# A change to a kernel

A Trainium2 kernel in raw Bass. Each change is traced through the code before it is run; then its result is given, and at the end why.

## The inputs

The reference program's inputs, by name, type and shape:

~~~text
x: float32 [3125, 64]
src: int32 [53125]
dst: int32 [53125]
edge_attr_3: float32 [53125, 3]
edge_weight: float32 [53125]
L1_gnn_eps: float32 [1]
L2_gnn_W_node: float32 [3, 64, 64]
L2_gnn_W_e1: float32 [3, 3, 64]
L2_gnn_b_e1: float32 [3, 64]
L2_gnn_W_e2: float32 [3, 64, 64]
L2_gnn_b_e2: float32 [3, 64]
L2_gnn_Wa1: float32 [3, 131, 64]
L2_gnn_ba1: float32 [3, 64]
L2_gnn_Wa2: float32 [3, 64, 1]
L2_gnn_ba2: float32 [3, 1]
L2_gnn_bias: float32 [3, 64]
L2_gnn_ln_g: float32 [3, 64]
L2_gnn_ln_b: float32 [3, 64]
L3_gnn_theta_forward: float32 [3, 64, 64]
L3_gnn_theta_backward: float32 [3, 64, 64]
~~~

## The kernel

This version passes the check below. Parts that the changes do not touch are left out, as marked.

~~~python
from contextlib import ExitStack, contextmanager
import concourse.bass as bass
from concourse import mybir
ALU = mybir.AluOpType
ACT = mybir.ActivationFunctionType
AX = mybir.AxisListType
F32 = mybir.dt.float32
BF16 = mybir.dt.bfloat16
I32 = mybir.dt.int32
U32 = mybir.dt.uint32
P = 128
D = 64
@contextmanager
def semaphore(nc, name):
    handle = nc.alloc_semaphore(name=name)
    yield handle
    nc.gpsimd.sem_clear(handle)
    nc.release_semaphore(handle)
def since(engine, sem, value):
    if not isinstance(value, int) or value > 0:
        engine.wait_ge(sem, value)
def rounds(engine, count, body, ahead=1):
    for i in range(ahead):
        body(i)
    with engine.Fori(ahead, count) as i:
        body(i)
# ... lines 27 to 30 left out
        self.blocks = -(-n_nodes // P)
# ... lines 32 to 39 left out
        tiles = n_edges // P + self.buckets
        self.tiles = -(-tiles // self.body) * self.body
        self.rec = 8
        self.dst_tiles = n_edges // P + self.blocks
        assert self.dst_tiles % self.body == 0
        self.split = 32
        self.split_used = 22
        self.ring = 5
        assert self.blocks % self.ring == 0
        self.hops = 10
        self.layers = 3
        self.keep = 0.9
# ... lines 52 to 54 left out
        self.div_mul, self.div_shift = 1311, 15
        assert all(q * self.div_mul >> self.div_shift == q // self.blocks for q in range(self.buckets + 1))
def edges_in(nc, g, S):
    R, NG, B = S.group_rows, S.groups, S.blocks
    with ExitStack() as ctx:
        sb = lambda name, shape, dt: ctx.enter_context(nc.sbuf_tensor(name, shape, dt))
        sem = lambda name: ctx.enter_context(semaphore(nc, name))
# ... lines 62 to 64 left out
        blk_i = [sb("src_blk_i", [R, NG * P], I32), sb("dst_blk_i", [R, NG * P], I32)]
# ... lines 66 to 71 left out
        turned = ctx.enter_context(nc.psum_tensor("turned", [P, 8, 512], F32))
        padded = sem("padded")
        s_in = sem("edges_landed")
        own = sem("split_steps")
        split = sem("rows_split")
# ... lines 77 to 80 left out
        block = ctx.enter_context(nc.Block())
        last = NG - 1
# ... lines 83 to 101 left out
        def _(pool):
            nc.gpsimd.memset(fill[:, :], -1.0).then_inc(filled, 1)
# ... lines 104 to 145 left out
        block = ctx.enter_context(nc.Block())
        @block.gpsimd
        def _(pool):
            nc.gpsimd.iota(g.iota_free[:, :], pattern=[[1, P]], base=0, channel_multiplier=0,
                           allow_small_or_imprecise_dtypes=True).then_inc(made, 1)
            nc.gpsimd.iota(g.iota_part[:, :], pattern=[[0, 1]], base=0, channel_multiplier=1,
                           allow_small_or_imprecise_dtypes=True).then_inc(made, 1)
# ... lines 153 to 160 left out
    B, T = S.blocks, S.in_tiles
# ... lines 162 to 164 left out
        sb = lambda name, shape, dt: ctx.enter_context(nc.sbuf_tensor(name, shape, dt))
        sem = lambda name: ctx.enter_context(semaphore(nc, name))
        dst_hot = sb("dst_hot", [P, T, B], BF16)
# ... lines 168 to 173 left out
        first = sb("first_tile", [B, B], F32)
        end = sb("end_tile", [B, B], F32)
# ... lines 176 to 184 left out
        hot = sem("one_hots")
        counted = sem("tiles_counted")
        copied = sem("counts_copied")
        own = sem("count_steps")
# ... lines 189 to 195 left out
        block = ctx.enter_context(nc.Block())
# ... lines 197 to 214 left out
            def step(ins):
                steps[0] += 1
                ins.then_inc(own, 1)
                dve.wait_ge(own, steps[0])
# ... lines 219 to 272 left out
def tile_tables(nc, g, S):
    B, NT, ND = S.blocks, S.tiles, S.dst_tiles
    NC = -(-(NT + 2) // P)
    with ExitStack() as ctx:
        sb = lambda name, shape, dt: ctx.enter_context(nc.sbuf_tensor(name, shape, dt))
        sem = lambda name: ctx.enter_context(semaphore(nc, name))
        firsts = sb("firsts", [P, B * B + 1], F32)
        le = sb("begun", [P, B * B + 1], F32)
        num = sb("tile_num", [P, NC], F32)
        cnt = sb("buckets_begun", [P, NC], F32)
        bucket = sb("bucket_row", [P, NC * P], F32)
        q_i = sb("q_i", [1, 2, NT], I32)
        d_firsts = sb("dst_firsts_sb", [1, B + 1], F32)
# ... lines 286 to 291 stand in the diff
        own = sem("table_steps")
        cnt_ready = sem("buckets_found")
        bucket_back = sem("bucket_row_landed")
        turned = sem("bucket_row_stored")
        block = ctx.enter_context(nc.Block())
        @block.gpsimd
        def _(pool):
            nc.gpsimd.iota(num[:, :], pattern=[[P, NC]], base=0, channel_multiplier=1,
                           allow_small_or_imprecise_dtypes=True).then_inc(numbered, 1)
            nc.gpsimd.iota(d_num[:, :], pattern=[[1, ND]], base=0, channel_multiplier=0,
                           allow_small_or_imprecise_dtypes=True).then_inc(numbered, 1)
        @block.sync
        def _(sp):
            sp.dma_start(firsts[:, :], g.first_tiles[:].unsqueeze(0).broadcast_to([P, B * B + 1])).then_inc(landed, 16)
            sp.dma_start(d_firsts[:, :], g.dst_firsts[:].unsqueeze(0)).then_inc(landed, 16)
# ... lines 307 to 309 left out
            sp.wait_ge(turned, 16)
            sp.dma_start(bucket[:, :], g.bucket_of[:].unsqueeze(0).broadcast_to([P, NC * P])).then_inc(bucket_back, 16)
        @block.vector
        def _(dve):
            steps = [0]
            def step(ins):
                steps[0] += 1
                ins.then_inc(own, 1)
                dve.wait_ge(own, steps[0])
            dve.wait_ge(landed, 32)
            dve.wait_ge(numbered, 2)
            for c in range(NC):
                ins = nc.vector.tensor_scalar(le[:, :], firsts[:, :], num[:, c:c + 1], 0.0, ALU.is_le, ALU.add,
                                              accum_out=cnt[:, c:c + 1])
# ... lines 324 to 329 stand in the diff
            step(nc.vector.tensor_scalar(g.dst_tab[:, :], d_cnt[:, :], -1.0, None, ALU.add))
            dve.wait_ge(bucket_back, 16)
            step(nc.vector.memset(g.same[:, :], 0.0))
# ... lines 333 to 340 left out
            tab = g.tab
# ... lines 342 to 351 left out
def slot_edges(nc, g, S):
    B, T, CH = S.blocks, S.in_tiles, S.rank_half
    C2 = 2 * CH
    NCH = T // C2
    with ExitStack() as ctx:
        sb = lambda name, shape, dt: ctx.enter_context(nc.sbuf_tensor(name, shape, dt))
        sem = lambda name: ctx.enter_context(semaphore(nc, name))
# ... lines 359 to 374 left out
        look_ps = ctx.enter_context(nc.psum_tensor("look_ps", [P, 4, 512], F32))
        shift_ps = ctx.enter_context(nc.psum_tensor("shift_ps", [P, 4, 512], F32))
        spread_free = sem("spread_free")
        landed = [sem("even_chunk_landed"), sem("odd_chunk_landed")]
# ... lines 379 to 381 left out
        own = sem("slot_steps")
# ... lines 383 to 386 left out
        block = ctx.enter_context(nc.Block())
        NS = 12
# ... lines 389 to 420 left out
                    def step(ins):
                        steps[0] += 1
                        ins.then_inc(own, 1)
                        dve.wait_ge(own, q * NS + steps[0])
# ... lines 425 to 483 left out
        landed = ctx.enter_context(semaphore(nc, "slots_landed"))
        block = ctx.enter_context(nc.Block())
        @block.sync
        def _(sp):
            sp.dma_start(g.recs[:, :, :].rearrange("p t f -> p (t f)"),
                         g.slots[:, :].rearrange("(p t) f -> p (t f)", p=P)).then_inc(landed, 16)
            sp.wait_ge(landed, 16)
# ... lines 491 to 506 left out
def numbers(nc, engine, ap, top):
    _, values = nc.values_load_multi_w_load_instructions(
        ap, engines=[engine], min_val=0, max_val=top,
        skip_runtime_bounds_check_because="stage 3 makes the row from counts of buckets, all of them in this range")
    return values
def build_matrices(nc, g, S):
    B, NT, U = S.blocks, S.tiles, S.body
    H = U // 2
    with ExitStack() as ctx:
# ... lines 516 to 530 stand in the diff
        rec_stage = sb("rec_stage", [P, C2, S.rec])
        index_stage = sb("index_stage", [P, C2], U32)
        copied = sem("records_staged")
        begun = sem("chunk_begun")
        block = ctx.enter_context(nc.Block())
        @block.gpsimd
        def _(pool):
# ... lines 538 to 582 stand in the diff
            top = (B + U - 1) * P
            with sp.Fori(0, NT // U) as i:
                for h in range(2):
                    blk_a, blk_b, row_c, row_w = (
                        numbers(nc, mybir.EngineType.SP, g.tab[0:1, f, bass.ds(i * U + h * H, H)], m)
                        for f, m in ((0, B), (1, B), (2, top), (3, top)))
# ... lines 589 to 598 stand in the diff
        landed = ctx.enter_context(semaphore(nc, "x_landed"))
        block = ctx.enter_context(nc.Block())
        full = (S.blocks - 1) * P
        @block.vector
        def _(dve):
            nc.vector.memset(g.x[:, S.blocks - 1, :], 0.0).then_inc(zero, 1)
        @block.sync
        def _(sp):
            sp.wait_ge(zero, 1)
            sp.dma_start(g.x[:, 0:S.blocks - 1, :], g.x_in[0:full, :].rearrange("(b p) d -> p b d", p=P)).then_inc(landed, 16)
            sp.dma_start(g.x[0:S.last_rows, S.blocks - 1, :], g.x_in[full:S.n, :]).then_inc(landed, 16)
            sp.wait_ge(landed, 32)
def spread(ap, n):
    return ap.unsqueeze(2).broadcast_to([ap.shape[0], ap.shape[1], n])
def degree_scales(nc, g, S):
    B = S.blocks
    with ExitStack() as ctx:
        sb = lambda name, shape, dt=F32: ctx.enter_context(nc.sbuf_tensor(name, shape, dt))
        sem = lambda name: ctx.enter_context(semaphore(nc, name))
        clipped = sb("clipped", [P, 3, B])
        root = sb("root", [P, 3, B])
        inv = sb("inverse_root", [P, 3, B])
# ... lines 621 to 626 stand in the diff
        def _(act):
            act.wait_ge(clip_ready, 1)
            nc.scalar.activation(root[:, :, :], clipped[:, :, :], ACT.Sqrt).then_inc(root_ready, 1)
        @block.vector
        def _(dve):
            steps = [0]
            def step(ins):
                steps[0] += 1
                ins.then_inc(own, 1)
                dve.wait_ge(own, steps[0])
# ... lines 637 to 643 left out
            clip.then_inc(clip_ready, 1)
            dve.wait_ge(root_ready, 1)
            step(nc.vector.reciprocal(inv[:, :, :], root[:, :, :]))
# ... lines 647 to 667 stand in the diff
        def _(sp):
            with sp.Fori(0, repeats) as r:
                for p in range(NP):
                    with sp.Fori(0, B // RING) as i:
                        for s in range(RING):
                            n = (r * NP + p) * B + i * RING + s
                            sp.wait_ge(free, n + 1)
# ... lines 675 to 680 stand in the diff
                    with pe.Fori(0, B // RING) as i:
                        for s in range(RING):
                            n = (r * NP + p) * B + i * RING + s
                            pe.wait_ge(landed[s], (r * NP + p) * (16 * B // RING) + i * 16 + 16)
                            pe.wait_ge(free, n + 1)
                            if s == 0:
                                pe.wait_ge(free, (r * NP + p) * B + RING)
# ... lines 688 to 726 stand in the diff
        sb = lambda n, shape, dt=F32: ctx.enter_context(nc.sbuf_tensor(f"{name}_{n}", shape, dt))
        sem = lambda n: ctx.enter_context(semaphore(nc, f"{name}_{n}"))
# ... lines 729 to 731 left out
        inv = sb("inv", [P, B])
        sq = sb("squares", [P, B, D])
        own = sem("steps")
        var_ready = sem("variance_ready")
        root_ready = sem("root_ready")
        block = ctx.enter_context(nc.Block())
        @block.scalar
        def _(act):
            act.wait_ge(var_ready, 1)
            nc.scalar.activation(root[:, :], var[:, :], ACT.Sqrt).then_inc(root_ready, 1)
        @block.vector
        def _(dve):
            steps = [0]
            def step(ins):
                steps[0] += 1
                ins.then_inc(own, 1)
                dve.wait_ge(own, steps[0])
# ... lines 749 to 761 left out
def first_layers(nc, g, S):
    B = S.blocks
# ... lines 764 to 779 stand in the diff
                sp.dma_start(eps1[:, :], g.eps1_in[:].unsqueeze(0).broadcast_to([P, 1])).then_inc(landed, 16)
            @block.vector
            def _(dve):
# ... lines 783 to 792 stand in the diff
    N = ND // G
    with ExitStack() as ctx:
        sb = lambda name, shape, dt=F32: ctx.enter_context(nc.sbuf_tensor(name, shape, dt))
        sem = lambda name: ctx.enter_context(semaphore(nc, name))
        recs = sb("dst_recs", [P, ND, R])
        left = sb("attr_left", [P, ND, 3])
        parts = sb("split_records", [P, ND, F], BF16)
# ... lines 800 to 805 left out
        ps = ctx.enter_context(nc.psum_tensor("records_ps", [P, 2, 512], F32))
        ps_b = ctx.enter_context(nc.psum_tensor("split_ps", [P, 2, 1024], BF16))
        landed = sem("dst_records_landed")
        own = sem("split_steps")
        copied = sem("records_copied")
        tr = sem("records_transposed")
        ready = sem("turned_ready")
        ready_b = sem("split_turned_ready")
        stored = [sem("even_turned_stored"), sem("odd_turned_stored")]
        block = ctx.enter_context(nc.Block())
# ... lines 816 to 833 left out
            def step(ins):
                steps[0] += 1
                ins.then_inc(own, 1)
                dve.wait_ge(own, steps[0])
# ... lines 838 to 876 left out
    B = S.blocks
    CH = [(c, min(4, B - c)) for c in range(0, B, 4)]
    with ExitStack() as ctx:
        sb = lambda name, shape, dt=F32: ctx.enter_context(nc.sbuf_tensor(f"l{l}_{name}", shape, dt))
        sem = lambda name: ctx.enter_context(semaphore(nc, f"l{l}_{name}"))
# ... lines 882 to 885 left out
        left = sb("left", [P, B, D])
# ... lines 887 to 890 left out
        ps = lambda name: ctx.enter_context(nc.psum_tensor(f"l{l}_{name}", [P, 2, 512], F32))
        t_ps, x_ps, n_ps = ps("turn_ps"), ps("hx_ps"), ps("table_ps")
        landed = sem("weights_landed")
        e1_landed = sem("edge_weights_landed")
        zeroed = sem("weights_zeroed")
        turned = sem("h_turned")
# ... lines 897 to 899 left out
        tab = sem("table_ready")
        tab_sb = sem("table_copied")
        tab_out = sem("table_stored")
        own = sem("node_steps")
        split_w = sem("edge_weights_split")
        placed = sem("edge_weights_placed")
        block = ctx.enter_context(nc.Block())
        @block.gpsimd
        def _(pool):
            nc.gpsimd.memset(g.w_edge[:, :], 0.0).then_inc(zeroed, 1)
# ... lines 910 to 964 left out
            def step(ins):
                steps[0] += 1
                ins.then_inc(own, 1)
                dve.wait_ge(own, steps[0])
# ... lines 969 to 997 left out
        def _(act):
            for c, (m0, k) in enumerate(CH):
                act.wait_ge(hx, c + 1)
                nc.scalar.copy(hx_t[:, m0 * P:(m0 + k) * P], x_ps[0:D, c % 2, 0:k * P]).then_inc(hx_sb, 1)
def edge_layer(nc, g, S, l):
    B, ND = S.blocks, S.dst_tiles
    H = 4
    K1 = S.split_used
    with ExitStack() as ctx:
        sb = lambda name, shape, dt=F32: ctx.enter_context(nc.sbuf_tensor(f"l{l}_{name}", shape, dt))
        sem = lambda name: ctx.enter_context(semaphore(nc, f"l{l}_{name}"))
        ps = lambda name, k: ctx.enter_context(nc.psum_tensor(f"l{l}_{name}", [P, k, 512], F32))
        split = sb("split", [K1, 2, H * P], BF16)
# ... lines 1011 to 1024 left out
        landed = [sem("even_rows_landed"), sem("odd_rows_landed")]
        gather_done = g.gather_done[l]
        indexed = sem("gather_index_ready")
        begun = sem("gather_begun")
# ... lines 1029 to 1034 left out
        weighed = sem("scores_weighed")
# ... lines 1036 to 1040 left out
        added = sem("sums_added")
        block = ctx.enter_context(nc.Block())
# ... lines 1043 to 1052 left out
            def pair(i):
                half(i * 2, 0)
                half(i * 2 + 1, 1)
# ... lines 1056 to 1141 left out
            def pair(i):
                relu(i * 2 + 2, 0)
                message(i * 2 + 1, 1)
                relu(i * 2 + 3, 1)
                message(i * 2 + 2, 0)
# ... lines 1147 to 1198 left out
        sem = lambda name: ctx.enter_context(semaphore(nc, f"l{l}_{name}"))
        back_ps = ctx.enter_context(nc.psum_tensor(f"l{l}_back_ps", [P, 4, 512], F32))
        turned = sem("sums_turned")
        block = ctx.enter_context(nc.Block())
        @block.tensor
        def _(pe):
            for m in range(B):
                nc.tensor.transpose(back_ps[:, m // 8, m % 8 * D:(m % 8 + 1) * D], g.sums_t[:, m, :], g.ident[0:D, 0:D]).then_inc(turned, 1)
        @block.vector
        def _(dve):
            for k in range(-(-B // 8)):
                m0, m1 = k * 8, min(B, k * 8 + 8)
                dve.wait_ge(turned, m1)
                nc.vector.tensor_copy(g.sums[:, m0:m1, :].rearrange("p b d -> p (b d)"), back_ps[:, k, 0:(m1 - m0) * D])
def attention_layers(nc, g, S):
    B, NT = S.blocks, S.tiles
    every = lambda row: row[:, :].unsqueeze(1).broadcast_to([P, B, D])
    with ExitStack() as ctx:
        sb = lambda name, shape, dt=F32: ctx.enter_context(nc.sbuf_tensor(name, shape, dt))
# ... lines 1218 to 1223 left out
        g.sums_t = sb("sums_turned", [D, B + 1, P])
        g.sums = sb("sums", [P, B, D])
# ... lines 1226 to 1235 left out
            def _(dve):
                nc.vector.tensor_copy(g.h[:, :, :], g.x[:, :, :])
                nc.vector.tensor_copy(g.select[:, :], g.ident[0:S.split_used, 0:1].broadcast_to([S.split_used, P]))
# ... lines 1239 to 1253 left out
def last_layer(nc, g, S):
    B = S.blocks
    K = 3
    with ExitStack() as ctx:
        sb = lambda name, shape, dt=F32: ctx.enter_context(nc.sbuf_tensor(name, shape, dt))
        w_inv2 = sb("w_inv_squared", [P, B])
        scaled = [sb("scaled_even", [P, B, D]), sb("scaled_odd", [P, B, D])]
        hop = [g.x] + [sb(f"hop_{k}", [P, B, D]) for k in (1, 2, 3)]
        with nc.Block() as block:
            @block.vector
            def _(dve):
                nc.vector.tensor_tensor(w_inv2[:, :], g.w_inv[:, :], g.w_inv[:, :], ALU.mult)
                nc.vector.tensor_tensor(scaled[0][:, :, :], g.x[:, :, :], spread(g.w_inv[:, :], D), ALU.mult)
        def finish(p, m, product):
            nc.vector.tensor_scalar(node(hop[p + 1], m), product, node_scale(g.w_inv, m), None, ALU.mult)
            return nc.vector.tensor_scalar(node(scaled[1 - p % 2], m), product, node_scale(w_inv2, m), None, ALU.mult)
        sweeps(nc, g, S, "normed", g.weights, 1, [(scaled[p % 2], scaled[1 - p % 2]) for p in range(K)], finish)
        with ExitStack() as ctx2:
# ... lines 1272 to 1275 left out
            t_ps = ctx2.enter_context(nc.psum_tensor("hop_turn_ps", [P, 2, 512], F32))
            o_ps = ctx2.enter_context(nc.psum_tensor("theta_ps", [P, 2, 512], F32))
# ... lines 1278 to 1281 left out
            def _(sp):
                for w, src in ((0, g.theta_f), (1, g.theta_b)):
                    sp.dma_start(theta[:, w, :, :], src[:, :, :].rearrange("k i o -> i k o")).then_inc(landed, 16)
# ... lines 1285 to 1313 left out
            def _(dve):
                for m in range(B):
                    dve.wait_ge(done, m + 1)
                    nc.vector.tensor_tensor(z[:, m, :], o_ps[:, m % 2, 0:D], g.x[:, m, :], ALU.add).then_inc(read, 1)
        layer_norm(nc, g, S, "norm3", scaled[0], g.x)
def store_features(nc, g, S):
    full = (S.blocks - 1) * P
    with semaphore(nc, "out_stored") as stored, nc.Block() as block:
        @block.sync
        def _(sp):
            sp.dma_start(g.out[0:full, :].rearrange("(b p) d -> p b d", p=P), g.x[:, 0:S.blocks - 1, :]).then_inc(stored, 16)
            sp.dma_start(g.out[full:S.n, :], g.x[0:S.last_rows, S.blocks - 1, :]).then_inc(stored, 16)
            sp.wait_ge(stored, 32)
class Arrays:
    pass
def graph_network(nc, x, src, dst, edge_attr_3, edge_weight, L1_gnn_eps, L2_gnn_W_node, L2_gnn_W_e1, L2_gnn_b_e1,
# ... lines 1330 to 1339 left out
    S = Shapes(x.shape[0], src.shape[0])
    B, T, NT = S.blocks, S.in_tiles, S.tiles
# ... lines 1342 to 1346 left out
    g.counts = dram("counts", [(B + S.body) * P, (B + 1) * P])
    g.weights = dram("weights", [(B + S.body) * P, (B + 1) * P])
# ... lines 1349 to 1354 left out
    with ExitStack() as ctx:
        sb = lambda name, shape, dt=F32: ctx.enter_context(nc.sbuf_tensor(name, shape, dt))
        g.ident = sb("ident", [P, P])
        g.iota_free = sb("iota_free", [P, P])
        g.iota_part = sb("iota_part", [P, 1])
# ... lines 1360 to 1369 stand in the diff
            g.rec = sb1("rec", [P, T, S.rec])
            g.src_blk = sb1("src_blk", [P, T])
# ... lines 1372 to 1375 left out
            with ExitStack() as ctx2:
                g.src_hot = ctx2.enter_context(nc.sbuf_tensor("src_hot", [P, T, B], BF16))
                g.start = ctx2.enter_context(nc.sbuf_tensor("start", [B, T + 1, B], F32))
# ... lines 1379 to 1388 stand in the diff
        first_layers(nc, g, S)
        attention_layers(nc, g, S)
# ... lines 1391 to 1395 left out
def kernel(**inputs):
# ... lines 1397 to 1405 left out
    shape = inputs["x"].shape
# ... lines 1407 to 1410 left out
~~~

## The check

Each version is built for the chip and then run in the instruction-level simulator with its race detector on. The run must end, and the outputs must be finite and agree with the reference within bounds. A version can fail by a data race, a semaphore race, a deadlock, NaN or inf, wrong values, a read of memory that it has not written, or a refusal by the build. The simulator fills memory that was never written with NaN and refuses most reads of bytes that still belong to an earlier tile.

## Change 1, to the kernel above

~~~diff
--- before.py
+++ after.py
@@ -286,6 +286,7 @@
         d_num = sb("dst_tile_num", [1, ND], F32)
         d_begun = sb("dst_begun", [1, ND, B + 1], F32)
         d_cnt = sb("dst_cnt", [1, ND], F32)
+        blk_i = sb("tile_blk_i", [P, 2, NC], I32)
         q_f = sb("q_f", [1, 6, NT], F32)
         landed = sem("firsts_landed")
         numbered = sem("tiles_numbered")
@@ -324,6 +325,13 @@
                 if c < NC - 1:
                     step(ins)
             ins.then_inc(cnt_ready, 1)
+            dve.wait_ge(cnt_ready, 1)
+            src_blk, dst_blk = g.tile_blk[:, 0, :], g.tile_blk[:, 1, :]
+            step(nc.vector.tensor_scalar(src_blk, cnt[:, :], -1.0, None, ALU.add))
+            step(nc.vector.tensor_scalar(blk_i[:, 0, :], src_blk, float(S.div_mul), None, ALU.mult))
+            step(nc.vector.tensor_scalar(blk_i[:, 1, :], blk_i[:, 0, :], S.div_shift, None, ALU.arith_shift_right))
+            step(nc.vector.tensor_copy(dst_blk, blk_i[:, 1, :]))
+            step(nc.vector.scalar_tensor_tensor(out=src_blk, in0=dst_blk, scalar=-float(B), in1=src_blk, op0=ALU.mult, op1=ALU.add))
             step(nc.vector.tensor_tensor(d_begun[:, :, :], d_firsts[:, :].unsqueeze(1).broadcast_to([1, ND, B + 1]),
                                          d_num[:, :].unsqueeze(2).broadcast_to([1, ND, B + 1]), ALU.is_le))
             step(nc.vector.tensor_reduce(d_cnt[:, :], d_begun[:, :, :], AX.X, ALU.add))
@@ -516,15 +524,15 @@
         sb = lambda name, shape, dt=F32: ctx.enter_context(nc.sbuf_tensor(name, shape, dt))
         sem = lambda name: ctx.enter_context(semaphore(nc, name))
         src_hot = sb("src_hot_e", [P, U, P])
-        dst_hot = sb("dst_hot_e", [P, U, P])
-        wsrc_hot = sb("wsrc_hot_e", [P, U, P])
-        one_w = sb("weight_and_one", [P, U, 2])
-        done = sb("block_done", [P, U, 2 * P])
+        dst_hot = sb("dst_hot_e", [P, U, P + 2])
+        wsrc_hot = sb("wsrc_hot_e", [P, U, P + 1])
+        done = sb("block_done", [P, U, 2, P])
         ps = ctx.enter_context(nc.psum_tensor("block_ps", [P, U, 512], F32))
         hot = sem("hots_ready")
+        weighed = sem("weights_on_hot")
         mult = sem("blocks_multiplied")
         ready = sem("blocks_ready")
-        degs = sem("degrees_added")
+        summed = sem("sums_taken")
         zero = sem("sums_zeroed")
         out = [sem(f"block_out_{s}") for s in range(U)]
         C2 = 2 * S.rank_half
@@ -538,45 +546,70 @@
             send_by_dst(nc, g, S, pool, C2, rec_stage, index_stage, g.sent, copied, begun)
         @block.vector
         def _(dve):
-            nc.vector.memset(done[:, U - 1, :], 0.0).then_inc(zero, 1)
-            nc.vector.memset(g.deg[:, :, :], 0.0).then_inc(zero, 1)
+            nc.vector.memset(done[:, U - 1, :, :], 0.0).then_inc(zero, 1)
+            nc.vector.memset(wsrc_hot[:, :, P:P + 1], 1.0).then_inc(zero, 1)
             dve.wait_ge(zero, 2)
+            def make(i, h):
+                four = slice(h * H, (h + 1) * H)
+                tiles = bass.ds(i * U + h * H, H)
+                rec = lambda f: g.recs[:, tiles, f].unsqueeze(2).broadcast_to([P, H, P])
+                io = g.iota_free[:, :].unsqueeze(1).broadcast_to([P, H, P])
+                since(dve, mult, (i - 1) * U + h * H + H)
+                nc.vector.tensor_tensor(src_hot[:, four, :], io, rec(0), ALU.is_equal).then_inc(hot, 1)
+                nc.vector.tensor_tensor(dst_hot[:, four, 0:P], io, rec(1), ALU.is_equal).then_inc(hot, 1)
+                nc.vector.tensor_copy(dst_hot[:, four, P:P + 2], g.recs[:, tiles, 2:4]).then_inc(hot, 1)
+            def take(i, h):
+                for k in range(H):
+                    s = h * H + k
+                    n = i * U + s
+                    dve.wait_ge(mult, n + 1)
+                    since(dve, out[s], i * 32)
+                    since(dve, ready, n)
+                    both = ps[:, s, :].rearrange("p (t c) -> p t c", t=2)[:, :, 0:P]
+                    nc.vector.scalar_tensor_tensor(out=done[:, s, :, :], in0=done[:, (s - 1) % U, :, :],
+                                                   scalar=g.same[:, bass.ds(n, 1)], in1=both,
+                                                   op0=ALU.mult, op1=ALU.add).then_inc(ready, 1)
+            make(0, 0)
+            def eight(i):
+                make(i, 1)
+                take(i, 0)
+                make(i + 1, 0)
+                take(i, 1)
+            eight(0)
+            with dve.Fori(1, NT // U - 1) as i:
+                eight(i)
+            make(NT // U - 1, 1)
+            take(NT // U - 1, 0)
+            take(NT // U - 1, 1)
+        @block.scalar
+        def _(act):
             def eight(i):
                 for h in range(2):
-                    blk_a = numbers(nc, mybir.EngineType.DVE, g.tab[0:1, 0, bass.ds(i * U + h * H, H)], B)
-                    blk_b = numbers(nc, mybir.EngineType.DVE, g.tab[0:1, 1, bass.ds(i * U + h * H, H)], B)
-                    since(dve, mult, i * U)
+                    act.wait_ge(hot, i * 6 + h * 3 + 1)
                     for k in range(H):
                         s = h * H + k
-                        rec = lambda f: g.recs[:, bass.ds(i * U + s, 1), f]
-                        nc.vector.tensor_scalar(src_hot[:, s, :], g.iota_free[:, :], rec(0), None, ALU.is_equal).then_inc(hot, 1)
-                        nc.vector.tensor_scalar(dst_hot[:, s, :], g.iota_free[:, :], rec(1), None, ALU.is_equal).then_inc(hot, 1)
-                        nc.vector.tensor_scalar(wsrc_hot[:, s, :], g.iota_free[:, :], rec(0), rec(2), ALU.is_equal, ALU.mult).then_inc(hot, 1)
-                        nc.vector.tensor_copy(one_w[:, s, :], g.recs[:, bass.ds(i * U + s, 1), 2:4]).then_inc(hot, 1)
-                    for k in range(H):
-                        s = h * H + k
-                        n = i * U + s
-                        dve.wait_ge(mult, n + 1)
-                        since(dve, out[s], i * 32)
-                        since(dve, ready, n)
-                        since(dve, degs, 2 * n)
-                        nc.vector.scalar_tensor_tensor(out=done[:, s, :], in0=done[:, (s - 1) % U, :], scalar=g.same[:, bass.ds(n, 1)],
-                                                       in1=ps[:, s, 0:2 * P], op0=ALU.mult, op1=ALU.add).then_inc(ready, 1)
-                        for blk, c0, c1 in ((blk_a[k], 0, 2), (blk_b[k], 2, 3)):
-                            d = g.deg[:, bass.ds(blk, 1), c0:c1].rearrange("p o c -> p (o c)")
-                            nc.vector.tensor_tensor(d, d, ps[:, s, 2 * P + c0:2 * P + c1], ALU.add).then_inc(degs, 1)
-            rounds(dve, NT // U, eight)
+                        nc.scalar.activation(wsrc_hot[:, s, 0:P], src_hot[:, s, :], ACT.Copy,
+                                             scale=g.recs[:, bass.ds(i * U + s, 1), 2]).then_inc(weighed, 1)
+                    act.wait_ge(mult, i * U + h * H + H)
+                    tiles = bass.ds(i * U + h * H, H)
+                    four = slice(h * H, (h + 1) * H)
+                    nc.scalar.copy(g.sums[:, 0:2, tiles], ps[:, four, P:P + 2].rearrange("p n c -> p c n")).then_inc(summed, 1)
+                    nc.scalar.copy(g.sums[:, 2, tiles], ps[:, four, 3 * P]).then_inc(summed, 1)
+            rounds(act, NT // U, eight)
         @block.tensor
         def _(pe):
+            pe.wait_ge(zero, 2)
             def eight(i):
-                for s in range(U):
-                    n = i * U + s
-                    pe.wait_ge(hot, 4 * n + 4)
-                    since(pe, degs, i * 2 * U)
-                    nc.tensor.matmul(ps[:, s, 0:P], src_hot[:, s, :], dst_hot[:, s, :], start=True, stop=True)
-                    nc.tensor.matmul(ps[:, s, 2 * P:2 * P + 2], src_hot[:, s, :], one_w[:, s, :], start=True, stop=True)
-                    nc.tensor.matmul(ps[:, s, P:2 * P], dst_hot[:, s, :], wsrc_hot[:, s, :], start=True, stop=True)
-                    nc.tensor.matmul(ps[:, s, 2 * P + 2:2 * P + 3], dst_hot[:, s, :], one_w[:, s, 1:2], start=True, stop=True).then_inc(mult, 1)
+                for h in range(2):
+                    pe.wait_ge(hot, i * 6 + h * 3 + 3)
+                    since(pe, ready, (i - 1) * U + h * H + H)
+                    since(pe, summed, (i - 1) * 4 + h * 2 + 2)
+                    for s in range(h * H, (h + 1) * H):
+                        n = i * U + s
+                        nc.tensor.matmul(ps[:, s, 0:P + 2], src_hot[:, s, :], dst_hot[:, s, :], start=True, stop=True)
+                        pe.wait_ge(weighed, n + 1)
+                        nc.tensor.matmul(ps[:, s, 2 * P:3 * P + 1], dst_hot[:, s, 0:P], wsrc_hot[:, s, :],
+                                         start=True, stop=True).then_inc(mult, 1)
             rounds(pe, NT // U, eight)
         @block.sync
         def _(sp):
@@ -589,10 +622,51 @@
                     for k in range(H):
                         s = h * H + k
                         sp.wait_ge(ready, i * U + s + 1)
-                        sp.dma_start(g.counts[bass.ds(row_c[k], P), bass.ds(blk_a[k] * P, P)], done[:, s, 0:P]).then_inc(out[s], 16)
-                        sp.dma_start(g.weights[bass.ds(row_w[k], P), bass.ds(blk_b[k] * P, P)], done[:, s, P:2 * P]).then_inc(out[s], 16)
+                        sp.dma_start(g.counts[bass.ds(row_c[k], P), bass.ds(blk_a[k] * P, P)], done[:, s, 0, :]).then_inc(out[s], 16)
+                        sp.dma_start(g.weights[bass.ds(row_w[k], P), bass.ds(blk_b[k] * P, P)], done[:, s, 1, :]).then_inc(out[s], 16)
             for s in range(U):
                 sp.wait_ge(out[s], 32 * (NT // U))
+def degrees(nc, g, S):
+    B, NT = S.blocks, S.tiles
+    NC = -(-NT // P)
+    with ExitStack() as ctx:
+        sb = lambda name, shape, dt=F32: ctx.enter_context(nc.sbuf_tensor(name, shape, dt))
+        sem = lambda name: ctx.enter_context(semaphore(nc, name))
+        hots = sb("tile_blk_hot", [P, 2, NC, B])
+        by_tile = sb("sums_by_tile", [P, NC, 3, P])
+        turn_ps = ctx.enter_context(nc.psum_tensor("sums_ps", [P, 4, 512], F32))
+        deg_ps = ctx.enter_context(nc.psum_tensor("degrees_ps", [P, 3, 512], F32))
+        turned = sem("sums_turned")
+        kept = sem("sums_kept")
+        added = sem("degrees_added")
+        tiles = lambda c: min(P, NT - c * P)
+        block = ctx.enter_context(nc.Block())
+        @block.tensor
+        def _(pe):
+            for c in range(NC):
+                n = tiles(c)
+                since(pe, kept, c - 3)
+                for k in range(3):
+                    mm = nc.tensor.transpose(turn_ps[0:n, c % 4, k * P:(k + 1) * P], g.sums[:, k, c * P:c * P + n], g.ident[:, :])
+                mm.then_inc(turned, 1)
+            pe.wait_ge(kept, NC + 1)
+            for k, end in ((0, 0), (1, 0), (2, 1)):
+                for c in range(NC):
+                    n = tiles(c)
+                    mm = nc.tensor.matmul(deg_ps[:, k, 0:B], by_tile[0:n, c, k, :], hots[0:n, end, c, :],
+                                          start=(c == 0), stop=(c == NC - 1))
+            mm.then_inc(added, 1)
+        @block.vector
+        def _(dve):
+            for c in range(NC):
+                dve.wait_ge(turned, c + 1)
+                n = tiles(c)
+                nc.vector.tensor_copy(by_tile[0:n, c, :, :].rearrange("p k n -> p (k n)"), turn_ps[0:n, c % 4, 0:3 * P]).then_inc(kept, 1)
+            nc.vector.tensor_tensor(hots[:, :, :, :], g.tile_blk[:, :, 0:NC].unsqueeze(3).broadcast_to([P, 2, NC, B]),
+                                    g.iota_free[:, 0:B].unsqueeze(1).unsqueeze(1).broadcast_to([P, 2, NC, B]),
+                                    ALU.is_equal).then_inc(kept, 1)
+            dve.wait_ge(added, 1)
+            nc.vector.tensor_copy(g.deg[:, :, :].rearrange("p b k -> p k b"), deg_ps[:, :, 0:B])
 def load_features(nc, g, S):
     with ExitStack() as ctx:
         zero = ctx.enter_context(semaphore(nc, "x_zeroed"))
@@ -621,6 +695,10 @@
         there = sb("has_weight", [P, B])
         own = sem("scale_steps")
         clip_ready = sem("clipped_ready")
+        most = sb("most_of_place", [P, 1])
+        most_ps = ctx.enter_context(nc.psum_tensor("most_ps", [P, 512], F32))
+        most_ready = sem("most_ready")
+        most_turned = sem("most_turned")
         root_ready = sem("roots_ready")
         block = ctx.enter_context(nc.Block())
         @block.scalar
@@ -647,21 +725,32 @@
             step(nc.vector.tensor_tensor(g.w_inv[:, :], inv[:, 2, :], there[:, :], ALU.mult))
             step(nc.vector.tensor_scalar(g.hop_last[:, :], inv[:, 1, :], S.keep, None, ALU.mult))
             step(nc.vector.tensor_tensor(g.hop[:, :], g.hop_last[:, :], inv[:, 0, :], ALU.mult))
-            step(nc.vector.tensor_scalar(g.rest_last[:, :, :], g.x[:, :, :], 1.0 - S.keep, None, ALU.mult))
-            step(nc.vector.tensor_tensor(g.rest[:, :, :], g.rest_last[:, :, :], spread(inv[:, 0, :], D), ALU.mult))
-            step(nc.vector.tensor_tensor(g.hs[0][:, :, :], g.x[:, :, :], spread(inv[:, 0, :], D), ALU.mult))
+            step(nc.vector.tensor_tensor(g.hs[:, :, :], g.x[:, :, :], spread(inv[:, 0, :], D), ALU.mult))
+            step(nc.vector.tensor_scalar(g.rest[:, :, :], g.hs[:, :, :], 1.0 - S.keep, None, ALU.mult))
+            nc.vector.tensor_reduce(most[:, :], g.deg[:, 0:B, 1], AX.X, ALU.max).then_inc(most_ready, 1)
+            dve.wait_ge(most_turned, 1)
+            step(nc.vector.tensor_reduce(g.most[:, :], most_ps[0:1, 0:P], AX.X, ALU.max))
+        @block.tensor
+        def _(pe):
+            pe.wait_ge(most_ready, 1)
+            nc.tensor.transpose(most_ps[0:1, 0:P], most[:, :], g.ident[:, :]).then_inc(most_turned, 1)
 def sweeps(nc, g, S, name, matrix, repeats, places, finish, clear_diagonal=False):
     B = S.blocks
     RING = S.ring
     with ExitStack() as ctx:
         sem = lambda n: ctx.enter_context(semaphore(nc, f"{name}_{n}"))
         rows = ctx.enter_context(nc.sbuf_tensor(f"{name}_rows", [P, RING, B * P], F32))
-        ps = ctx.enter_context(nc.psum_tensor(f"{name}_ps", [P, RING, 512], F32))
+        prod = ctx.enter_context(nc.sbuf_tensor(f"{name}_product", [D, RING, P], F32))
+        prod_ps = ctx.enter_context(nc.psum_tensor(f"{name}_product_ps", [P, 4, 512], F32))
+        back_ps = ctx.enter_context(nc.psum_tensor(f"{name}_back_ps", [P, 4, 512], F32))
+        prod_at = lambda s: prod_ps[0:D, s // 2, s % 2 * 256:s % 2 * 256 + P]
+        back_at = lambda s: back_ps[:, s // 2, s % 2 * 256:s % 2 * 256 + D]
         landed = [sem(f"row_landed_{s}") for s in range(RING)]
         free = sem("row_free")
         cleared = sem("diagonal_cleared")
         summed = sem("product_summed")
-        own = sem("sweep_steps")
+        copied = sem("product_copied")
+        turned = sem("product_turned")
         block = ctx.enter_context(nc.Block())
         NP = len(places)
         @block.sync
@@ -675,6 +764,9 @@
                             sp.dma_start(rows[:, s, :], matrix[bass.ds((i * RING + s) * P, P), 0:B * P]).then_inc(landed[s], 16)
         @block.tensor
         def _(pe):
+            def turn(n, s):
+                pe.wait_ge(copied, n + 1)
+                nc.tensor.transpose(back_at(s), prod[:, s, :], g.ident[0:D, 0:D]).then_inc(turned, 1)
             with pe.Fori(0, repeats) as r:
                 for p in range(NP):
                     h = places[p][0]
@@ -688,39 +780,178 @@
                             if clear_diagonal:
                                 pe.wait_ge(cleared, n + 1)
                             for k in range(B):
-                                mm = nc.tensor.matmul(ps[:, s, 0:D], rows[:, s, k * P:(k + 1) * P], h[:, k, :],
+                                mm = nc.tensor.matmul(prod_at(s), h[:, k, :], rows[:, s, k * P:(k + 1) * P],
                                                       start=(k == 0), stop=(k == B - 1))
                             mm.then_inc(summed, 1)
+                            if s:
+                                turn(n - 1, s - 1)
+                        turn(n, s)
+        @block.scalar
+        def _(act):
+            with act.Fori(0, repeats * NP * B // RING) as i:
+                for s in range(RING):
+                    act.wait_ge(summed, i * RING + s + 1)
+                    nc.scalar.copy(prod[:, s, :], prod_at(s)).then_inc(copied, 1)
         @block.vector
         def _(dve):
             dve.sem_inc(free, RING)
             with dve.Fori(0, repeats) as r:
                 for p in range(NP):
                     with dve.Fori(0, B // RING) as i:
-                        for s in range(RING):
-                            n = (r * NP + p) * B + i * RING + s
+                        def clear(s):
                             if clear_diagonal:
                                 dve.wait_ge(landed[s], (r * NP + p) * (16 * B // RING) + i * 16 + 16)
                                 own_block = rows[:, s, bass.ds((i * RING + s) * P, P)]
                                 nc.vector.tensor_tensor(own_block, own_block, g.off_diagonal[:, :], ALU.mult).then_inc(cleared, 1)
-                            dve.wait_ge(summed, n + 1)
-                            finish(p, i * RING + s, ps[:, s, 0:D]).then_inc(free, 1)
+                        clear(0)
+                        for s in range(RING):
+                            n = (r * NP + p) * B + i * RING + s
+                            if s + 1 < RING:
+                                clear(s + 1)
+                            dve.wait_ge(turned, n + 1)
+                            finish(p, i * RING + s, back_at(s)).then_inc(free, 1)
 def node(ap, m):
     return ap[:, bass.ds(m, 1), :].rearrange("p o d -> p (o d)")
 def node_scale(ap, m):
     return ap[:, bass.ds(m, 1)]
+def hops_from_dram(nc, g, S):
+    with ExitStack() as ctx:
+        other = ctx.enter_context(nc.sbuf_tensor("hs_other", [P, S.blocks, D], F32))
+        rest_last = ctx.enter_context(nc.sbuf_tensor("rest_last", [P, S.blocks, D], F32))
+        hs = [g.hs, other]
+        with nc.Block() as block:
+            @block.vector
+            def _(dve):
+                nc.vector.tensor_scalar(rest_last[:, :, :], g.x[:, :, :], 1.0 - S.keep, None, ALU.mult)
+        def even_odd(p, m, product):
+            return nc.vector.scalar_tensor_tensor(out=node(hs[1 - p], m), in0=product, scalar=node_scale(g.hop, m),
+                                                  in1=node(g.rest, m), op0=ALU.mult, op1=ALU.add)
+        def last(p, m, product):
+            if p == 0:
+                return even_odd(p, m, product)
+            return nc.vector.scalar_tensor_tensor(out=node(g.hs, m), in0=product, scalar=node_scale(g.hop_last, m),
+                                                  in1=node(rest_last, m), op0=ALU.mult, op1=ALU.add)
+        pairs = [(hs[0], hs[1]), (hs[1], hs[0])]
+        sweeps(nc, g, S, "hop", g.counts, S.hops // 2 - 1, pairs, even_odd)
+        sweeps(nc, g, S, "lasthop", g.counts, 1, pairs, last)
+def hops_on_chip(nc, g, S):
+    B, G = S.blocks, S.ring
+    NG = B // G
+    with ExitStack() as ctx:
+        counts = ctx.enter_context(nc.sbuf_tensor("counts_on_chip", [P, B, B * P], BF16))
+        half = B * P // 2
+        with ExitStack() as ctx2:
+            stage = ctx2.enter_context(nc.sbuf_tensor("counts_stage", [P, 2, B * P], F32))
+            landed = [ctx2.enter_context(semaphore(nc, f"counts_landed_{s}")) for s in range(2)]
+            by_act = ctx2.enter_context(semaphore(nc, "left_half_converted"))
+            by_dve = ctx2.enter_context(semaphore(nc, "right_half_converted"))
+            block = ctx2.enter_context(nc.Block())
+            @block.sync
+            def _(sp):
+                for m in range(B):
+                    since(sp, by_act, m - 1)
+                    since(sp, by_dve, m - 1)
+                    sp.dma_start(stage[:, m % 2, :], g.counts[m * P:(m + 1) * P, 0:B * P]).then_inc(landed[m % 2], 16)
+            @block.scalar
+            def _(act):
+                for m in range(B):
+                    act.wait_ge(landed[m % 2], m // 2 * 16 + 16)
+                    nc.scalar.copy(counts[:, m, 0:half], stage[:, m % 2, 0:half]).then_inc(by_act, 1)
+            @block.vector
+            def _(dve):
+                for m in range(B):
+                    dve.wait_ge(landed[m % 2], m // 2 * 16 + 16)
+                    nc.vector.tensor_copy(counts[:, m, half:], stage[:, m % 2, half:]).then_inc(by_dve, 1)
+        sb = lambda n, shape, dt=F32: ctx.enter_context(nc.sbuf_tensor(n, shape, dt))
+        sem = lambda n: ctx.enter_context(semaphore(nc, n))
+        parts = [sb("parts_even", [P, B, 3, D], BF16), sb("parts_odd", [P, B, 3, D], BF16)]
+        total = sb("hop_total", [P, G, D])
+        left = sb("hop_left", [P, G, D])
+        rest = sb("hop_rest", [P, G, D])
+        ps = ctx.enter_context(nc.psum_tensor("hop_ps", [P, 8 * 512], F32))
+        summed = sem("block_summed")
+        read = sem("group_read")
+        h_done = sem("group_split")
+        own = sem("hop_steps")
+        first = sem("first_split_steps")
+        block = ctx.enter_context(nc.Block())
+        def place(m):
+            return bass.ds(m * 256, 3 * D)
+        @block.tensor
+        def _(pe):
+            def pair(r):
+                for p in range(2):
+                    w = r * 2 + p
+                    for q in range(NG):
+                        n = w * NG + q
+                        with pe.Fori(0, G) as m:
+                            since(pe, read, n - 1)
+                            for k in range(B):
+                                if q == 0 and k % G == 0:
+                                    pe.wait_ge(h_done, n + k // G + 1)
+                                mm = nc.tensor.matmul(ps[:, place(m + (p + q) % 2 * G)],
+                                                      counts[:, bass.ds(m + q * G, 1), k * P:(k + 1) * P].rearrange("p o c -> p (o c)"),
+                                                      parts[p][:, k, :, :].rearrange("p t d -> p (t d)"),
+                                                      start=(k == 0), stop=(k == B - 1))
+                            mm.then_inc(summed, 1)
+            rounds(pe, S.hops // 2 - 1, pair)
+            pair(S.hops // 2 - 1)
+        @block.vector
+        def _(dve):
+            NS = 6
+            def split(value, to, step):
+                step(nc.vector.tensor_copy(to[:, :, 0, :], value))
+                step(nc.vector.tensor_tensor(left[:, :, :], value, to[:, :, 0, :], ALU.subtract))
+                step(nc.vector.tensor_copy(to[:, :, 1, :], left[:, :, :]))
+                step(nc.vector.tensor_tensor(left[:, :, :], left[:, :, :], to[:, :, 1, :], ALU.subtract))
+                nc.vector.tensor_copy(to[:, :, 2, :], left[:, :, :]).then_inc(h_done, 1)
+            steps = [0]
+            def first_step(ins):
+                steps[0] += 1
+                ins.then_inc(first, 1)
+                dve.wait_ge(first, steps[0])
+            for q in range(NG):
+                since(dve, h_done, q)
+                split(g.hs[:, q * G:(q + 1) * G, :], parts[0][:, q * G:(q + 1) * G, :, :], first_step)
+            def group(w, p, q, last=False):
+                n = w * NG + q
+                steps[0] = 0
+                def step(ins):
+                    steps[0] += 1
+                    ins.then_inc(own, 1)
+                    before = (S.hops - 1) * NG * NS + q * 2 if last else n * NS
+                    dve.wait_ge(own, before + steps[0])
+                blocks = slice(q * G, (q + 1) * G)
+                dve.wait_ge(h_done, n + NG)
+                dve.wait_ge(summed, n * G + G)
+                places = ps[:, (p + q) % 2 * G * 256:((p + q) % 2 + 1) * G * 256].rearrange("p (m c) -> p m c", c=256)
+                nc.vector.tensor_reduce(total[:, :, :], places[:, :, 0:3 * D].rearrange("p m (t d) -> p m d t", d=D),
+                                        AX.X, ALU.add).then_inc(read, 1)
+                dve.wait_ge(read, n + 1)
+                scale = g.hop_last if last else g.hop
+                step(nc.vector.tensor_tensor(total[:, :, :], total[:, :, :], spread(scale[:, blocks], D), ALU.mult))
+                if last:
+                    step(nc.vector.tensor_scalar(rest[:, :, :], g.x[:, blocks, :], 1.0 - S.keep, None, ALU.mult))
+                    nc.vector.tensor_tensor(g.hs[:, blocks, :], total[:, :, :], rest[:, :, :], ALU.add).then_inc(h_done, 1)
+                    return
+                step(nc.vector.tensor_tensor(total[:, :, :], total[:, :, :], g.rest[:, blocks, :], ALU.add))
+                split(total[:, :, :], parts[1 - p][:, blocks, :, :], step)
+            def sweep(w, p, last=False):
+                for q in range(NG):
+                    group(w, p, q, last)
+            def pair(r):
+                sweep(r * 2, 0)
+                sweep(r * 2 + 1, 1)
+            rounds(dve, S.hops // 2 - 1, pair)
+            sweep(S.hops - 2, 0)
+            sweep(S.hops - 1, 1, last=True)
 def hops(nc, g, S):
-    def even_odd(p, m, product):
-        return nc.vector.scalar_tensor_tensor(out=node(g.hs[1 - p], m), in0=product, scalar=node_scale(g.hop, m),
-                                              in1=node(g.rest, m), op0=ALU.mult, op1=ALU.add)
-    def last(p, m, product):
-        if p == 0:
-            return even_odd(p, m, product)
-        return nc.vector.scalar_tensor_tensor(out=node(g.hs[0], m), in0=product, scalar=node_scale(g.hop_last, m),
-                                              in1=node(g.rest_last, m), op0=ALU.mult, op1=ALU.add)
-    pairs = [(g.hs[0], g.hs[1]), (g.hs[1], g.hs[0])]
-    sweeps(nc, g, S, "hop", g.counts, S.hops // 2 - 1, pairs, even_odd)
-    sweeps(nc, g, S, "lasthop", g.counts, 1, pairs, last)
+    most = nc.values_load(g.most[0:1, 0:1], min_val=0, max_val=S.e,
+                          skip_runtime_bounds_check_because="a count of edges")
+    with nc.If(most > 256):
+        hops_from_dram(nc, g, S)
+    with nc.Else():
+        hops_on_chip(nc, g, S)
 def layer_norm(nc, g, S, name, z_in, out, before=None, after=None):
     B = S.blocks
     with ExitStack() as ctx:
@@ -764,16 +995,16 @@
     with ExitStack() as ctx:
         sb = lambda name, shape, dt=F32: ctx.enter_context(nc.sbuf_tensor(name, shape, dt))
         g.rest = sb("rest", [P, B, D])
-        g.rest_last = sb("rest_last", [P, B, D])
-        g.hs = [sb("hs_even", [P, B, D]), sb("hs_odd", [P, B, D])]
+        g.hs = sb("hs", [P, B, D])
         g.hop = sb("hop", [P, B])
         g.hop_last = sb("hop_last", [P, B])
+        g.most = sb("most", [1, 1], I32)
         eps1 = sb("one_plus_eps", [P, 1])
         degree_scales(nc, g, S)
         hops(nc, g, S)
         def add_x(step):
-            step(nc.vector.tensor_tensor(g.hs[0][:, :, :], g.hs[0][:, :, :], g.x[:, :, :], ALU.add))
-        layer_norm(nc, g, S, "norm0", g.hs[0], g.x, add_x)
+            step(nc.vector.tensor_tensor(g.hs[:, :, :], g.hs[:, :, :], g.x[:, :, :], ALU.add))
+        layer_norm(nc, g, S, "norm0", g.hs, g.x, add_x)
         with semaphore(nc, "eps_landed") as landed, nc.Block() as block:
             @block.sync
             def _(sp):
@@ -783,10 +1014,10 @@
                 dve.wait_ge(landed, 16)
                 nc.vector.tensor_scalar(eps1[:, :], eps1[:, :], 1.0, None, ALU.add)
         def neighbours(p, m, product):
-            return nc.vector.scalar_tensor_tensor(out=node(g.hs[0], m), in0=node(g.x, m), scalar=eps1[:, 0:1],
+            return nc.vector.scalar_tensor_tensor(out=node(g.hs, m), in0=node(g.x, m), scalar=eps1[:, 0:1],
                                                   in1=product, op0=ALU.mult, op1=ALU.add)
-        sweeps(nc, g, S, "weighted", g.weights, 1, [(g.x, g.hs[0])], neighbours, clear_diagonal=True)
-        layer_norm(nc, g, S, "norm1", g.hs[0], g.x, add_x)
+        sweeps(nc, g, S, "weighted", g.weights, 1, [(g.x, g.hs)], neighbours, clear_diagonal=True)
+        layer_norm(nc, g, S, "norm1", g.hs, g.x, add_x)
 def split_slots(nc, g, S):
     ND, R, F = S.dst_tiles, S.rec, S.split
     G = 4
@@ -1360,10 +1591,8 @@
         g.earlier = sb("earlier", [P, P])
         g.before = sb("before", [P, P])
         g.off_diagonal = sb("off_diagonal", [P, P])
-        g.same = sb("same_bucket", [P, NT + 1])
-        g.tab = sb("tab", [1, 4, NT], I32)
         g.dst_tab = sb("dst_tab", [1, S.dst_tiles], I32)
-        g.deg = sb("degrees", [P, B + 1, 3])
+        g.deg = sb("degrees", [P, B, 3])
         constants(nc, g, S)
         with ExitStack() as ctx1:
             sb1 = lambda name, shape, dt=F32: ctx1.enter_context(nc.sbuf_tensor(name, shape, dt))
@@ -1379,10 +1608,15 @@
                 g.shift = ctx2.enter_context(nc.sbuf_tensor("shift", [B, B], F32))
                 count_buckets(nc, g, S)
                 slot_edges(nc, g, S)
+            g.same = sb1("same_bucket", [P, NT + 1])
+            g.tab = sb1("tab", [1, 4, NT], I32)
+            g.tile_blk = sb1("tile_blk", [P, 2, -(-(NT + 2) // P)])
+            g.sums = sb1("tile_sums", [P, 3, NT])
             tile_tables(nc, g, S)
             g.recs = sb1("recs", [P, NT, S.rec])
             load_slots(nc, g, S)
             build_matrices(nc, g, S)
+            degrees(nc, g, S)
         g.x = sb("x", [P, B, D])
         g.w_inv = sb("w_inv", [P, B])
         load_features(nc, g, S)
~~~

### Trace

1. Hunks in order.
 - `tile_tables`: adds `blk_i`; five stepped Vector instructions fill `g.tile_blk`.
 - `build_matrices`: widens `dst_hot` to P+2 and `wsrc_hot` to P+1; two matmuls per tile into bank s; adds `weighed` and `summed`; ScalarE now reads `ps`.
 - `degrees`: new; 4+3 PSUM banks, with `turned`, `kept`, `added`.
 - `degree_scales`: adds `most` and `g.most`.
 - `sweeps`: product turned round; `prod_ps` and `back_ps` take 4 banks each, two places per bank; adds `copied` and `turned`.
 - `hops`: a branch between `hops_from_dram` and `hops_on_chip`, the latter with `counts`, `parts` and `hop_ps`.
 - First layers and `graph_network`: `g.hs` becomes one tensor; `g.same`, `g.tab`, `g.tile_blk`, `g.sums` go to `sb1`.

2. Does `g.tile_blk` match the tiles? `num` is c*128+p, so `cnt[p, c]` belongs to tile c*128+p. `div_mul` 1311 with shift 15 indicates B = 25. The largest q is 625: 625*1311 = 819375, below 2^24, and the shift gives 25. The remainder is 0. Each instruction waits on `own`, and the first follows `dve.wait_ge(cnt_ready, 1)`. A padding tile adds nothing provided its record rows are filled with -1, by lines not printed. The table closes on the stepped waits.

3. Do the halves of `build_matrices` hang? U = 8, H = 4. `make(0,0)` raises `hot` to 3 and `make(0,1)` to 6. ScalarE waits for 1, writes four scaled hots, then waits `mult` 4. TensorE waits `hot` 3 and `weighed` 1 to 4, so `mult` reaches 4; `take(0,0)` proceeds. At i = 1, h = 0, TensorE needs `ready` 4 and `summed` 2, both from the first half. At i = 1, `make(1,1)` needs `mult` 8, already seen by `take(0,1)`. The tail makes half 1 and takes both. No cycle exists.

4. Who protects the hots? Rewriting `src_hot` waits for `mult`, and each second matmul waits for `weighed`, so ScalarE has read it. ScalarE overwrites `wsrc_hot` after the `hot` count that follows the same `mult`. The ones column comes from the memset, which TensorE awaits with `zero` 2. Columns P:P+2 hold source sums and column 3P the destination count. These byte-level uses are ordered.

5. May ScalarE and VectorE meet in a bank? `act.wait_ge(mult, i * U + h * H + H)` is followed by reads of `ps[:, four, ...]`. The take reads the same bank s after `dve.wait_ge(mult, n + 1)`. For i = 0, h = 0, both may read bank 3 once `mult` is 4. No `summed` wait stands on VectorE and no `ready` wait on ScalarE. The Trainium skill's page "PSUM — Partial Sum Buffer" counts reads against reads in one bank and quadrant as a collision. The question stays open against this change.

6. `degrees`: for c = 4, `since(pe, kept, 1)` covers bank 0. The last chunk uses n partitions in the transpose, copy and matmul alike. `kept` NC+1 includes `hots`. The three accumulations have separate banks, and the final copy follows `added`. Ends 0, 0, 1 match the former blk_a, blk_a, blk_b. This function closes.

7. `degree_scales`: `rest` is now (x*inv)*0.1, the same product up to rounding. The maximum is transposed by TensorE after `most_ready` and reduced after `most_turned`, then stored as int32. Counts up to 256 are exact in BF16, so the branch threshold is sound.

8. Ring reuse in `sweeps`, RING = 5: tile n waits `free` n+1. DVE starts `free` at 5, so n = 5 requires finish(0), which implies turned(0) and copied(0). `prod` and both PSUM places are free then. The last turn of each round uses s = 4. With `clear_diagonal`, `clear(s + 1)` precedes the wait for product s and needs only its landed row, so no hang arises. Slot reuse is good.

9. Different slots need a bank check. `prod_at(0)` is bank 0 columns 0:128 and `prod_at(1)` is bank 0 columns 256:384, both on partitions 0 to 63. TensorE finishes n = 0 and increments `summed`; ScalarE starts `nc.scalar.copy(prod[:, s, :], prod_at(s))`. TensorE goes straight to n = 1, whose waits are `landed[1]`, `free` 2 and possibly `cleared` 2. `pe.wait_ge(copied, n + 1)` stands in `turn(n-1)`, after those matmuls. So a TensorE write and a ScalarE read share bank 0 and its quadrants unordered. The old code gave each s its own bank. Semaphores must guard by bank and quadrant, the same skill page says, and disjoint columns do not help.

10. `back_at` has the same shape. `turn(0,0)` lets VectorE run finish(0) on bank 0; `turn(1,1)` waits only for `copied` 2 and writes the same bank at column 256. A middle pair, s = 2 and 3, repeats it in bank 1. The weighted and normed sweeps run whatever the branch chooses.

11. `hops_on_chip`: groups alternate slots 0 to 4 and 5 to 9 of 256 columns. Slots 4 and 5 share bank 2. Group n = 1 waits `read` 0, so TensorE writes slot 5 while VectorE may still reduce slot 4. For n = 2, `read` 1 frees group 0 alone, while group 1's slot 5 may be under reading. Step counts close: six `own` per group, two in the last sweep; `h_done` is 5 after the first split, and sweep w awaits w*5+k//5+1.

12. Space: counts are 25*3200*2 = 160000 bytes and the stage 25600, together 185600. `g.x`, `rest` and `hs` add 19200, and the five printed constant squares 2560: 207360 against about 212992. The tensors left out of this sum keep it from being a final total, so this remains a lesser risk. The conditional operands and shapes show no visible illegality.

13. Forecast: byte ranges are ordered throughout, but bank sharing between engines is unguarded in four places. The strongest is TensorE writing `prod_at(1)` beside ScalarE reading `prod_at(0)`; the earliest in the program is the read pair in `build_matrices`. A PSUM bank conflict is expected, with doubt over how strictly disjoint columns are judged by the check; a space refusal ranks behind it.

Verdict before the run: it fails with a data race (chance of passing: 42 in 100).

### Result

The version failed with a data race.

~~~text
PsumBankConflict: PSUM bank conflict (core 0): Activation READ(block_ps) and the earlier DVE READ(block_ps) both use PSUM bank 0, partitions 0-31, and nothing orders them: the earlier instruction is DVE instruction #888 and engine Activation is only synchronized with DVE instructions through #884.
Prior Instruction I-2080 : DVE TensorScalarPtr wait:S[blocks_multiplied]>=1 out=[dt.float32@block_done_set:[[2048, 128], [1, 256]]] in=[dt.float32@block_done_set+1792:[[2048, 128], [1, 256]], dt.float32@same_bucket_set:[[1041, 128], [1, 1]], dt.float32@block_ps_set:[[4096, 128], [256, 2], [1, 128]]] op0=AluOpType.mult reverse0=False op1=AluOpType.add reverse1=False apply_transpose=False is_tensor_scalar_addr=False is_scalar_tensor_tensor=True is_tensor_tensor_scan=False negate_second_output=False  update:S[blocks_ready]++1
Current Instruction I-2295 : ACT TensorCopy wait:S[blocks_multiplied]>=4 out=[dt.float32@tile_sums_set:[[3120, 128], [1040, 2], [1, 4]]] in=[dt.float32@block_ps_set+128:[[4096, 128], [1, 2], [512, 4]]]  update:S[sums_taken]++1
~~~

## Trying a fix

Step 5: I-2080, `take` after `blocks_multiplied` 1, and I-2295, the ScalarE copy after 4, both read bank 0 of `block_ps`; Activation knows DVE only through #884, not #888. ScalarE must follow `ready`. Steps 9, 10 and 11 name the slips also mended.

~~~diff
--- before.py
+++ after.py
@@ -591,5 +591,5 @@
                         nc.scalar.activation(wsrc_hot[:, s, 0:P], src_hot[:, s, :], ACT.Copy,
                                              scale=g.recs[:, bass.ds(i * U + s, 1), 2]).then_inc(weighed, 1)
-                    act.wait_ge(mult, i * U + h * H + H)
+                    act.wait_ge(ready, i * U + h * H + H)
                     tiles = bass.ds(i * U + h * H, H)
                     four = slice(h * H, (h + 1) * H)
@@ -744,6 +744,6 @@
         prod_ps = ctx.enter_context(nc.psum_tensor(f"{name}_product_ps", [P, 4, 512], F32))
         back_ps = ctx.enter_context(nc.psum_tensor(f"{name}_back_ps", [P, 4, 512], F32))
-        prod_at = lambda s: prod_ps[0:D, s // 2, s % 2 * 256:s % 2 * 256 + P]
-        back_at = lambda s: back_ps[:, s // 2, s % 2 * 256:s % 2 * 256 + D]
+        prod_at = lambda s: prod_ps[0:D, s % 4, 0:P]
+        back_at = lambda s: back_ps[:, s % 4, 0:D]
         landed = [sem(f"row_landed_{s}") for s in range(RING)]
         free = sem("row_free")
@@ -767,4 +767,6 @@
             def turn(n, s):
                 pe.wait_ge(copied, n + 1)
+                if s % 4 == 0:
+                    pe.wait_ge(free, n + RING)
                 nc.tensor.transpose(back_at(s), prod[:, s, :], g.ident[0:D, 0:D]).then_inc(turned, 1)
             with pe.Fori(0, repeats) as r:
@@ -890,5 +892,5 @@
                                 if q == 0 and k % G == 0:
                                     pe.wait_ge(h_done, n + k // G + 1)
-                                mm = nc.tensor.matmul(ps[:, place(m + (p + q) % 2 * G)],
+                                mm = nc.tensor.matmul(ps[:, place(m + (p + q) % 2 * (G + 1))],
                                                       counts[:, bass.ds(m + q * G, 1), k * P:(k + 1) * P].rearrange("p o c -> p (o c)"),
                                                       parts[p][:, k, :, :].rearrange("p t d -> p (t d)"),
@@ -925,5 +927,6 @@
                 dve.wait_ge(h_done, n + NG)
                 dve.wait_ge(summed, n * G + G)
-                places = ps[:, (p + q) % 2 * G * 256:((p + q) % 2 + 1) * G * 256].rearrange("p (m c) -> p m c", c=256)
+                at = (p + q) % 2 * (G + 1) * 256
+                places = ps[:, at:at + G * 256].rearrange("p (m c) -> p m c", c=256)
                 nc.vector.tensor_reduce(total[:, :, :], places[:, :, 0:3 * D].rearrange("p m (t d) -> p m d t", d=D),
                                         AX.X, ALU.add).then_inc(read, 1)
~~~

`ready` follows `mult`, so ScalarE reads after both writer and VectorE. In `sweeps` only slots 0 and 4 share a bank: `copied` already orders the products, and `free` at n + 5 means finish(n-1) is over, which needs only an earlier turn. The second group in `hop_ps` starts at column 1536, bank 3, and ends at 2816 of 4096. No cycle appears; SBUF space and left-out lines remain the risk. Chance of passing: 77 in 100.

The patched version passed the check.

The run confirms that the reported bank conflict is gone; the patched version was not run on a chip. It cures the fault. ScalarE now begins weighing the next half only after VectorE has taken all four tiles of this one. The try's "must" is too strict: VectorE waiting for `summed` before its takes would order the two reads as well. At slot 4 `free` at n + RING is more order than needed, since n + 2 already covers slot 0's read. The hunks in `sweeps` and `hops_on_chip` had no run of their own, so none is proven alone. The printed text does not show which branch of `hops` the input takes, so the run may not have executed the `hops_on_chip` hunk, which then rests on the code alone.

## Why change 1 failed

The rule, from the Trainium skill's PSUM page: ScalarE and VectorE may not access one bank and quadrant at once, reads against reads and disjoint columns included. In the older kernel VectorE alone read `block_ps`.

A chip would be harmed when the reads overlap in time: the page measured `PSUM_COLLISION`, status 1004 and wrong data for ScalarE and VectorE reads. This kernel on a chip: not run.

The trace in hindsight. The forecast was right, and step 5 decided it. It took bank 3 as its example where the message names bank 0; the same waits leave both open. The result settles step 13's doubt: disjoint columns are judged a conflict. The faults of steps 9, 10 and 11 never showed in a run, because the first one ended it, but the code supports them, and the patched version orders or separates those banks too. Step 12's lesser space risk did not come about: both versions were built and ran.

To carry over. When a change lets two engines access the same PSUM bank and quadrant, by reads or writes, check that waits order one access after the other, or move one to another bank or quadrant. Two readers that both wait on the producing matmul are not ordered against each other, and disjoint columns do not help.
